# A change to a kernel

A Trainium2 kernel in raw Bass. Each change is traced through the code before it is run; then its result is given, and at the end why.

## The inputs

From the reference program:

~~~python
kernel_name = 'mk_prb_d1_jaxref_r8_b8db9f'
~~~

The reference program's inputs, by name, type and shape:

~~~text
L0_attn_x: float32 [4, 512, 256]
L0_attn_Wq: float32 [256, 256]
L0_attn_Wk: float32 [256, 16]
L0_attn_Wv: float32 [256, 16]
L0_attn_Wo: float32 [256, 256]
L0_attn_bo: float32 [256]
L0_ffn_router_w: float32 [256, 64]
L0_ffn_router_bias: float32 [64]
L0_ffn_wg: float32 [64, 256, 64]
L0_ffn_wu: float32 [64, 256, 64]
L0_ffn_wd: float32 [64, 64, 256]
L0_ffn_swg: float32 [2, 256, 256]
L0_ffn_swu: float32 [2, 256, 256]
L0_ffn_swd: float32 [2, 256, 256]
~~~

## The kernel

This version passes the check below. Parts that the changes do not touch are left out, as marked.

~~~python
import itertools
from contextlib import ExitStack
import numpy as np
import concourse.bass as bass
from concourse import mybir
B, L, D = 4, 512, 256
H, HD = 16, 16
ROT = HD // 4
WINDOW = 64
ROPE_BASE = 10000.0
MASKED = -1.0e9
E, F, TOPK = 64, 64, 4
S, HS = 2, 256
P = 128
NT = B * L // P
TPB = L // P
NC = D // P
QB = P // WINDOW
NBLK = NT * TOPK + E - 1
NQK = (H + 1) * HD
NPROJ = NQK + HD + E
FC = S * HS // P
QPARTS = (0, 0, 0, 1, 1, 2)
KPARTS = (0, 1, 2, 0, 1, 0)
SROWS = len(QPARTS) * HD
MROWS = 2
GT = 2
WE = 2 * NC * F
EPS = 1e-5
def layout_constants():
# ... lines 31 to 33 left out
    part = np.arange(P)
    rows = lambda a: np.ascontiguousarray(a.reshape(TPB, P, ROT).transpose(1, 0, 2).reshape(P, TPB * ROT))
    f32 = {
# ... lines 37 to 39 left out
        "ends": np.tile(P * np.arange(E), (P, 1)),
# ... lines 41 to 45 left out
    first = band & (j[None, :] >= WINDOW)
# ... lines 47 to 63 left out
SEMAPHORES = (
    "x0 x1 x2 x3 c32 router wproj c16 bias scattered wsh wshd wo v1_0 v1_1 v1_2 v1_3 placed0 placed1 bo aT_stored0 aT_stored1 "
    "w0 w1 w2 w3 w4 w5 w6 w7 wdn aT_back0 aT_back1 aT_back2 aT_back3 acc0 acc1 acc2 acc3 xrow0 xrow1 xrow2 xrow3 xrow4 xrow5 xrow6 xrow7 y0 y1 y2 y3 y4 y5 out "
    "x_T logits proj q_T k_T by_query max_T by_key weighted o_T a_T shared projected g_T up down "
# ... lines 68 to 75 stand in the diff
    for n, w in widths.items():
        r[n] = t[:, o:o + w]
        o += w
    return r
# ... lines 80 to 82 left out
    def take(self, n, dt=mybir.dt.float32):
        wide = dt in (mybir.dt.float32, mybir.dt.int32, mybir.dt.uint32)
        words = n if wide else n // 2
        v = self.t[:, self.o:self.o + words]
        self.o += words
        assert self.o <= self.t.shape[1], (self.o, self.t.shape)
        return v if dt == mybir.dt.float32 else v.bitcast(dt)
def build(nc, x, Wq, Wk, Wv, Wo, bo, router_w, router_bias, wg, wu, wd, swg, swu, swd, c32, c16, w32, w16, out):
# ... lines 91 to 97 left out
    psum = ctx.enter_context(nc.psum_tensor("bank", [P, 8 * 512], f32))
    bank = [psum[:, i * 512:(i + 1) * 512] for i in range(8)]
    cf, cb = sb("cf", [P, c32.shape[1]]), sb("cb", [P, c16.shape[1]], bf16)
# ... lines 101 to 103 left out
    xall = sb("xall", [P, NT * TOPK * D])
    spare = sb("spare", [P, 4864])
    bias_sb = sb("bias_sb", [P, E])
    pos_f = sb("pos_f", [P, NT, TOPK])
    slot_i, y_row = sb("slot_i", [P, NT, TOPK], i32), sb("y_row", [P, NT, TOPK], i32)
    gate = sb("gate", [P, NT, TOPK])
    wslice = sb("wslice", [1, 3, P], i32)
# ... lines 111 to 115 left out
    k32, k16 = columns(cf, w32), columns(cb, w16)
    ident, identb = k32["ident"], k16["identb"]
    sm = Region(small)
    stats = sm.take(TPB * 6).rearrange("p (t s) -> p t s", s=6)
    mv = sm.take(NT * 2).rearrange("p (t s) -> p t s", s=2)
    var, rstd, newt = sm.take(NT), sm.take(NT), sm.take(NT)
# ... lines 122 to 128 stand in the diff
    diag, onesf = brow[:, 0:P], brow[:, P:2 * P]
    EG = 8
    GW = EG * WE
    x_b = x.rearrange("b (t p) d -> b p t d", p=P)
    xio = Region(wall[:, 6 * GW:])
    x_in = [xio.take(TPB * D).rearrange("p (t d) -> p t d", d=D) for _ in range(B)]
    early = Region(spare)
    x_n = [early.take(TPB * D).rearrange("p (t d) -> p t d", d=D) for _ in range(B)]
    ar = Region(xall)
    qk = ar.take(NT * NQK).rearrange("p (t h d) -> p t h d", h=H + 1, d=HD)
    ktok = ar.take(NT * (SROWS + MROWS), bf16).rearrange("p (t n) -> p t n", t=NT)
    krope = [ar.take(TPB * ROT).rearrange("p (t d) -> p t d", d=ROT) for _ in range(4)]
    krest = [ar.take(TPB * HD).rearrange("p (t d) -> p t d", d=HD) for _ in range(2)]
    wproj = ar.take(NC * NPROJ).rearrange("p (c n) -> p c n", c=NC)
    qtok = [ar.take(H * SROWS, bf16).rearrange("p (h c d) -> p h c d", h=H, d=HD) for _ in range(2)]
# ... lines 144 to 150 stand in the diff
    probs = [ar.take(H * WINDOW) for _ in range(2)]
    oT = ar.take(4 * P).rearrange("p (g n) -> p g n", g=4)
    a_tok = ar.take(D)
    maxf = [ar.take(H) for _ in range(2)]
    negmax = [ar.take(MROWS * H, bf16).rearrange("p (m n) -> p m n", m=MROWS) for _ in range(2)]
    negmaxT = [ar.take(P, bf16) for _ in range(2)]
    rden = ar.take(H)
# ... lines 158 to 161 left out
    member = rt.take(NT * E, bf16).rearrange("p (t e) -> p t e", e=E)
    product = rt.take(NT * E).rearrange("p (t e) -> p t e", e=E)
    expo = biased
    NX, NB, NY, NW = 8, 3, 6, 4
# ... lines 166 to 177 left out
    GN = GT * P
# ... lines 179 to 186 left out
    hs = [af.take(FC * GN).rearrange("p (k n) -> p k n", k=FC) for _ in range(2)]
    th, ah = [af.take(GN) for _ in range(2)], [af.take(GN) for _ in range(2)]
    yk = wall[:, 0:NT * TOPK * D].rearrange("p (t k d) -> p t k d", t=NT, k=TOPK)
    out_t = out.rearrange("b (t p) d -> (b t) p d", p=P)
    small_bank = bank[6]
    small16 = small_bank[:, :].bitcast(bf16)
    rows = lambda w: w.rearrange("(p c) n -> p c n", c=NC)
    PER_T = QB * 2
    LOADS = {"wproj": 3 * 16, "wsh": 2 * S * 16, "wo": 4 * 16, "w": 2 * NC * 16, "wdn": E // EG * 16}
    XT = lambda T: (T + 1) * PER_T
    last_fill = 1 + 2
    def shared_units():
        for g in range(NT // GT + 1):
            for k in range(FC):
                if g < NT // GT:
                    yield "hidden", g * FC + k
# ... lines 203 to 215 stand in the diff
    N_Y_ACT = sum(not on_dve(i) for i in range(NBLK))
    def y_copied(i):
        done = sum(on_dve(j) == on_dve(i) for j in range(i + 1))
        return (s["y_out_dve"] if on_dve(i) else s["y_out"]), done
    y_bank = lambda i: bank[5 + i % 2][:, 0:D]
    def tensor(pe):
        small_reader, wide_reader = [], []
        def wide_free():
            for sem, n in wide_reader[-1]:
                pe.wait_ge(sem, n)
        def small_free():
            if small_reader:
                sem, n = small_reader[-1]
                pe.wait_ge(sem, n)
        def transpose_x(T):
# ... lines 231 to 237 stand in the diff
            pe.transpose(bank[T % 2][:, P:2 * P], x_n[b][:, t, 1::NC], ident).then_inc(s["x_T"], 1)
        def logits(T):
            if T == 0:
                pe.wait_ge(s["router"], 16)
            pe.wait_ge(s["xT_out"], T + 1)
            for c in range(NC):
                ins = pe.matmul(bank[2 + T // 8][:, T % 8 * E:(T % 8 + 1) * E], xnT[:, c, T * P:(T + 1) * P],
                                wproj[:, c, NQK + HD:], start=c == 0, stop=c == NC - 1)
            ins.then_inc(s["logits"], 1)
        def project(T):
            if T == 0:
                pe.wait_ge(s["wproj"], LOADS["wproj"])
            if T == 4:
                pe.wait_ge(s["proj_qk"], 2)
                pe.wait_ge(s["proj_v"], 2)
            if T == 5:
                pe.wait_ge(s["proj_qk"], 4)
                pe.wait_ge(s["proj_v"], 4)
            if T > 5:
                wide_free()
            for c in range(NC):
                ins = pe.matmul(proj_bank(T)[:, 0:NQK + HD], xnT[:, c, T * P:(T + 1) * P], wproj[:, c, 0:NQK + HD],
                                start=c == 0, stop=c == NC - 1)
            ins.then_inc(s["proj"], 1)
            if T >= 5:
                wide_reader.append(((s["proj_qk"], T + 1), (s["proj_v"], T + 1)))
        def stack(T, i):
            if T == 0 and i == 0:
# ... lines 266 to 282 stand in the diff
            if w == 0:
                pe.wait_ge(s["k_out"], T + 1)
                pe.wait_ge(s["q_out"], 2 * T + 2)
            n = PER_T * T + 2 * w
            if n:
                pe.wait_ge(s["max"], n)
            m = k16["mask_first" if t == 0 and w == 0 else "mask"].unsqueeze(1).to_broadcast([P, 4, P])
            for e in range(2):
                pe.matmul(bank[e][:, :].rearrange("p (g n) -> p g n", g=4), identb, m, start=True, stop=False,
                          skip_group_check=True)
# ... lines 293 to 299 stand in the diff
            pe.wait_ge(s["mpart"], 2 * T + 2)
            small_free()
            pe.transpose(small16[0:MROWS * H, 0:P], negmax[T % 2].rearrange("p m n -> p (m n)"),
                         identb).then_inc(s["max_T"], 1)
            small_reader.append((s["max_out"], T + 1))
        def scores(T, w):
            b, t = divmod(T, TPB)
            at = t * P + w * WINDOW
            if w == 0:
                pe.wait_ge(s[f"placed{T % 2}"], (T // 2 + 1) * MROWS * 16)
# ... lines 310 to 312 left out
                pe.wait_ge(s["logit"], 2)
            for e in range(2):
                n = PER_T * T + 2 * w + e
                if n >= 2:
# ... lines 317 to 323 stand in the diff
            pe.wait_ge(s["exp"], 2 * n + 2)
            if w == 1:
                v = v0[:, T, :]
            else:
                v = v1[:, T, :]
                if T % TPB == 0:
# ... lines 330 to 335 stand in the diff
            ins.then_inc(s["weighted"], 1)
        def tokens(T):
            pe.wait_ge(s["o_out"], T + 1)
            small_free()
            for g in range(4):
                ins = pe.transpose(small_bank[:, g * P:(g + 1) * P], oT[:, g, :], ident)
            ins.then_inc(s["o_T"], 1)
            small_reader.append((s["a_tok"], T + 1))
        def attention(T):
            pe.wait_ge(s["a_tok"], T + 1)
            for c in range(NC):
                ins = pe.transpose(small_bank[:, c * P:(c + 1) * P], a_tok[:, c * P:(c + 1) * P], ident)
# ... lines 348 to 378 stand in the diff
            wide_reader.append(((s["wslice"], 1),))
            yield
        def shared():
            banks = [bank[i] for i in (0, 4, 7, 1, 2)]
            reader = [None] * len(banks)
            for n, (kind, i) in enumerate(shared_units()):
# ... lines 385 to 388 left out
                if kind == "hidden":
                    g, k = divmod(i, FC)
                    ex, f0 = divmod(k * P, HS)
                    if i == 0:
                        pe.wait_ge(s["wsh"], LOADS["wsh"])
                    for half in range(2):
                        for c in range(NC):
                            ins = pe.matmul(o[:, half * GN:(half + 1) * GN], wsh[:, c, half, ex, f0:f0 + P],
# ... lines 397 to 399 left out
                else:
# ... lines 401 to 409 left out
                    for k in range(FC):
                        ins = pe.matmul(o[:, 0:D], hs[T // GT % 2][:, k, t * P:(t + 1) * P], wshd[:, k, :], start=False,
# ... lines 412 to 414 left out
        def turn(b):
# ... lines 416 to 421 left out
            for c in range(NC):
                ins = pe.transpose(o[:, c * P:(c + 1) * P], xrow[b % NX][:, c::NC], ident)
# ... lines 424 to 430 left out
        def up(i):
# ... lines 432 to 438 left out
            for c in range(NC):
                ins = pe.matmul(bank[1 + i % NB][:, 0:P], wcur[i % NW][:, c * 2 * F:(c + 1) * 2 * F],
# ... lines 441 to 446 left out
        def down(i):
            if i == 0:
                pe.wait_ge(s["aT"], NT)
                pe.wait_ge(s["o_out"], NT)
                pe.wait_ge(s["wdn"], LOADS["wdn"])
# ... lines 452 to 455 left out
            o = pe.snap(down_reg[i // 4 % 2][i % 4], min_val=0, max_val=(E // 2 - 1) * D)
            pe.matmul(y_bank(i), hT[i % NB], wdn[:, bass.ds(o, D)], start=True, stop=True).then_inc(s["down"], 1)
        for T in range(NT):
# ... lines 459 to 473 stand in the diff
        for T in range(NT + 2):
            steps = route_at(T)
# ... lines 476 to 481 stand in the diff
                scores(T - 1, 0)
            for _ in range(steps[0]):
                next(route, None)
            if T < NT:
# ... lines 486 to 499 stand in the diff
                next(route, None)
# ... lines 501 to 509 stand in the diff
            for _ in range(steps[3] + steps[4]):
                next(route, None)
        for _ in route:
            pass
# ... lines 514 to 523 left out
            find_block(i + 1)
        pe.wait_ge(s["q_out"], 2 * NT)
        shared()
# ... lines 527 to 538 stand in the diff
            act.activation(newt[:, ts], var[:, ts], ACT.Sqrt).then_inc(s["root"], 1)
        def copy_xT(T):
            act.wait_ge(s["x_T"], T + 1)
            act.activation(xnT[:, :, T * P:(T + 1) * P], bank[T % 2][:, 0:D].rearrange("p (c n) -> p c n", c=NC),
                           ACT.Copy).then_inc(s["xT_out"], 1)
        def copy_qk(T):
            act.wait_ge(s["proj"], T + 1)
            act.activation(qk[:, T].rearrange("p h d -> p (h d)"), proj_bank(T)[:, 0:NQK], ACT.Copy).then_inc(s["proj_qk"], 1)
        def copy_logits(i):
# ... lines 548 to 575 stand in the diff
            for e in range(2):
                if n >= 2 and e == 0:
                    act.wait_ge(s["weighted"], n - 1)
                act.wait_ge(s["by_key"], 2 * n + e + 1)
                act.activation(probs[n % 2][:, e * 512:(e + 1) * 512], bank[2 + e][:, :], ACT.Exp).then_inc(s["exp"], 1)
        def output(T):
            act.wait_ge(s["weighted"], QB * T + 2)
            if T:
                act.wait_ge(s["o_T"], T)
            act.activation(oT.rearrange("p g (w q) -> p w g q", w=QB),
                           bank[5][:, :].rearrange("p (w g q) -> p w g q", w=QB, g=4), ACT.Copy).then_inc(s["o_out"], 1)
        def attention(T):
# ... lines 588 to 590 left out
            act.activation(aTb[T % 2], small_bank[:, 0:D].rearrange("p (c n) -> p c n", c=NC), ACT.Copy).then_inc(s["aT"], 1)
        def routing():
            for _ in range(SLOTS_AT + 2):
                yield
            act.wait_ge(s["shifted"], 1)
            act.activation(expo, expo, ACT.Exp).then_inc(s["expo"], 1)
            yield
        def shared():
            banks = [bank[i] for i in (0, 4, 7, 1, 2)]
            for n, (kind, i) in enumerate(shared_units()):
                if kind == "hidden":
                    act.wait_ge(s["shared"], i + 1)
                    if i >= 2:
                        act.wait_ge(s["ah"], i - 1)
# ... lines 605 to 611 stand in the diff
                act.wait_ge(s["by_key"], XT(NT - 1))
                act.wait_ge(s["weighted"], QB * NT)
                act.wait_ge(s["a_T"], NT)
            act.wait_ge(s["g_T"], b + 1)
            act.activation(xall[:, b * D:(b + 1) * D], bank[7 * (b % 2)][:, 0:D], ACT.Copy).then_inc(s["gT_out"], 1)
        def silu(i):
# ... lines 618 to 620 left out
            act.activation(sg[i % NB][0:F], bank[1 + i % NB][0:F, 0:P], ACT.Silu).then_inc(s["silu"], 1)
        def copy_y(i):
# ... lines 623 to 625 left out
            if i >= NY:
                act.wait_ge(s[f"y{i % NY}"], i // NY * 16)
            act.activation(yb[i % NY], y_bank(i), ACT.Copy).then_inc(s["y_out"], 1)
# ... lines 629 to 652 stand in the diff
        for _ in range(FIRST_STEPS):
# ... lines 654 to 676 stand in the diff
                copy_qk(T + PROJECT)
            if T >= NT:
                for b in range(2 * (T - NT), 2 * (T - NT) + 2):
# ... lines 680 to 682 left out
        for _ in route:
# ... lines 684 to 692 left out
    def vector(dve):
# ... lines 694 to 698 left out
        def moments(b):
            dve.wait_ge(s[f"x{b}"], 16)
            for t in range(TPB):
                dve.bn_stats(stats[:, t, :], x_in[b][:, t, :]).then_inc(s["stats"], 1)
            for t in range(TPB):
                dve.wait_ge(s["stats"], b * TPB + t + 1)
                dve.bn_aggr(mv[:, b * TPB + t, :], stats[:, t, :]).then_inc(s["moments"], 1)
        def variance(n):
            ts = slice(NORM[n][0] * TPB, (NORM[n][-1] + 1) * TPB)
            dve.wait_ge(s["moments"], ts.stop)
            dve.tensor_scalar(var[:, ts], mv[:, ts, 1], EPS, None, ALU.add).then_inc(s["var"], 1)
        def scale(n):
            ts = slice(NORM[n][0] * TPB, (NORM[n][-1] + 1) * TPB)
            dve.wait_ge(s["root"], n + 1)
            rs(dve.reciprocal(rstd[:, ts], newt[:, ts]))
            rs(dve.tensor_tensor(newt[:, ts], rstd[:, ts], rstd[:, ts], ALU.mult))
            rs(dve.tensor_tensor(newt[:, ts], newt[:, ts], var[:, ts], ALU.mult))
            rs(dve.tensor_scalar(newt[:, ts], newt[:, ts], -0.5, 1.5, ALU.mult, ALU.add))
# ... lines 717 to 723 stand in the diff
        def copy_v(T):
            dve.wait_ge(s["proj_qk"], T + 1)
            dve.tensor_copy(v0[:, T, 0:HD], proj_bank(T)[:, NQK:NQK + HD]).then_inc(s["proj_v"], 1)
        def stack(T):
            b, t = divmod(T, TPB)
            dve.wait_ge(s["k_T"], T + 1)
            if t == 0 and b >= 2:
# ... lines 731 to 736 stand in the diff
                dve.tensor_reduce(maxf[T % 2][:, w * 8 + 4 * e:w * 8 + 4 * e + 4],
                                  bank[e][:, :].rearrange("p (g n) -> p g n", g=4), AX.X, ALU.max,
                                  negate=True).then_inc(s["max"], 1)
        def split(T):
            m, f = negmax[T % 2], maxf[T % 2]
            dve.wait_ge(s["max"], XT(T))
            if T >= 2:
                dve.wait_ge(s["max_T"], T - 1)
            dve.tensor_copy(m[:, 0, :], f).then_inc(s["mpart"], 1)
            dve.wait_ge(s["mpart"], 2 * T + 1)
            dve.tensor_tensor(m[:, 1, :], f, m[:, 0, :], ALU.subtract).then_inc(s["mpart"], 1)
# ... lines 748 to 751 left out
            dve.tensor_copy(negmaxT[T % 2][0:MROWS * H, :], small16[0:MROWS * H, 0:P]).then_inc(s["max_out"], 1)
# ... lines 753 to 762 left out
        def chain(ins):
            route_n[0] += 1
            ins.then_inc(s["route"], 1)
            dve.wait_ge(s["route"], route_n[0])
        over_tiles = lambda v: v.unsqueeze(1).to_broadcast([P, NT, E])
        over_k = lambda v: v.unsqueeze(2).to_broadcast([P, NT, TOPK])
        def routing():
# ... lines 770 to 779 left out
            for t in range(NT):
                ins = dve.max(top8[:, t, :], biased[:, t, :])
# ... lines 782 to 784 left out
            for t in range(NT):
                ins = dve.max_index(arg8[:, t, :], top8[:, t, :], biased[:, t, :])
# ... lines 787 to 790 left out
            for k in range(TOPK):
                chain(dve.tensor_tensor(onehot[:, k], over_tiles(k16["ramp"][:, 0:E]),
                                        pick[:, k, :].unsqueeze(2).to_broadcast([P, NT, E]), ALU.is_equal))
                yield
            chain(dve.tensor_tensor(member, onehot[:, 0], onehot[:, 1], ALU.add))
            chain(dve.tensor_tensor(member, member, onehot[:, 2], ALU.add))
# ... lines 797 to 813 stand in the diff
                chain(dve.tensor_tensor(product, onehot[:, k], biased, ALU.mult))
                yield
                chain(dve.tensor_reduce(pos_f[:, :, k], product, AX.X, ALU.add))
                yield
            dve.tensor_copy(slot_i[:, :, :], pos_f[:, :, :]).then_inc(s["slots"], 1)
            chain(dve.scalar_tensor_tensor(y_row[:, :, :].rearrange("p t k -> p k t"), pick, float(P),
                                           pos_f[:, :, :].rearrange("p t k -> p k t"), ALU.mult, ALU.add))
            chain(dve.scalar_tensor_tensor(ends, ends, 1.0, k32["ends"], ALU.max, ALU.add))
# ... lines 822 to 825 left out
            dve.memset(onesf, 1.0).then_inc(s["diag"], 1)
# ... lines 827 to 837 left out
            dve.tensor_scalar(wslice[0:1, 2, :], diag[0:1, :], float(D), None, ALU.mult).then_inc(s["wslice"], 1)
# ... lines 839 to 857 left out
            dve.tensor_tensor(gate[:, :, :], gate[:, :, :], over_k(emax), ALU.mult).then_inc(s["gate"], 1)
        def hidden(i):
# ... lines 860 to 863 left out
            for half in (slice(0, F), slice(F, P)):
                ins = dve.scalar_tensor_tensor(hT[i % NB][half], u, halfmask[half, i:i + 1], sg[i % NB][0:F],
# ... lines 866 to 873 left out
            dve.tensor_copy(yb[i % NY], y_bank(i)).then_inc(s["y_out_dve"], 1)
# ... lines 875 to 883 left out
                    dve.scalar_tensor_tensor(ah[i % 2], th[i % 2], 1.0, o[:, 0:GN], ALU.add, ALU.mult).then_inc(s["ah"], 1)
# ... lines 885 to 893 left out
                    dve.tensor_tensor(acc[:, T, :], acc[:, T, :], o[:, 0:D], ALU.add).then_inc(s["based"], 1)
# ... lines 895 to 897 left out
        def sum_up(T):
# ... lines 899 to 902 left out
            for k in range(TOPK):
                if T == NT - 1:
                    dve.wait_ge(s[f"last_fetched{k}"], 16)
                if k:
                    dve.wait_ge(s["sum"], TOPK * T + k)
                dve.scalar_tensor_tensor(a, yk[:, T, k, :], gate[:, T, k:k + 1], a, ALU.mult,
                                         ALU.add).then_inc(s["sum"], 1)
        moments(0)
        variance(0)
        moments(1)
        scale(0)
        normalize(0, 0)
# ... lines 915 to 957 stand in the diff
        for _ in route:
            pass
        for i in range(NBLK):
# ... lines 961 to 966 left out
    def gpsimd(pool):
        pool.memset(v0[:, :, :], 1.0).then_inc(s["v_fill"], 1)
        pool.memset(v1[:, :, :], 1.0).then_inc(s["v_fill"], 1)
        pool.wait_ge(s["v_fill"], 2)
        pool.memset(v1[0:WINDOW, :, 0:HD], 0.0).then_inc(s["v_fill"], 1)
# ... lines 972 to 976 left out
        def prep(ins):
# ... lines 978 to 980 left out
        def prepare_k(b):
# ... lines 982 to 999 left out
            prep(pool.tensor_copy(parts[:, :, 1:5:3, :], twice(krest[0])))
            prep(pool.tensor_tensor(krest[1], krest[0], parts[:, :, 1, :], ALU.subtract))
            pool.tensor_copy(parts[:, :, 2, :], krest[1]).then_inc(s["k_split"], 1)
# ... lines 1003 to 1028 stand in the diff
                    pool.indirect_dma_start(out=xs_d, out_offset=bass.IndirectOffsetOnAxis(ap=slot_i[:, T, k:k + 1], axis=0),
                                            in_=x_n[b][:, t, :], in_offset=None).then_inc(s["scattered"], 16)
                    yield
        expert_reg = [ctx.enter_context(pool.register(f"expert{i}")) for i in range(4)]
        def pick_weights(i):
            if i == 0:
                pool.wait_ge(s["wslice"], 1)
                pool.wait_ge(s["scattered"], NT * TOPK * 16)
            if i < E and i % EG == 0:
                pool.wait_ge(s[f"w{i // EG}"], LOADS["w"])
            if i >= NW:
                pool.wait_ge(s["up"], i - NW + 1)
            if i % 4 == 0:
# ... lines 1042 to 1078 stand in the diff
        for i in range(NBLK):
            pick_weights(i)
        pool.wait_ge(s["weights"], NBLK)
        for i in range(NBLK - NY, NBLK):
# ... lines 1083 to 1085 left out
        for T in range(NT):
            for k in range(TOPK):
# ... lines 1088 to 1090 left out
                if k % 2:
# ... lines 1092 to 1094 left out
                    pool.tensor_tensor(acc[:, T, cols], acc[:, T, cols], bo_sb[:, cols], ALU.add).then_inc(s["begun"], 1)
    def sync(sp):
        for b in range(B):
            sp.dma_start(x_in[b], x_b[b]).then_inc(s[f"x{b}"], 16)
        def load_experts(groups):
            for i in groups:
                es = slice(i * EG, (i + 1) * EG)
                for g, w in enumerate((wg, wu)):
                    src = w[es].rearrange("e (p c) f -> p c e f", c=NC)
                    for c in range(NC):
# ... lines 1105 to 1112 stand in the diff
        def load_v1(b):
            ts = slice(b * TPB, (b + 1) * TPB)
            sp.wait_ge(s["proj_v"], (b + 1) * TPB)
            sp.dma_start(v1[WINDOW:P, ts, 0:HD], v0[0:WINDOW, ts, 0:HD]).then_inc(s[f"v1_{b}"], 16)
            sp.dma_start(v1[0:WINDOW, b * TPB + 1:(b + 1) * TPB, 0:HD],
                         v0[WINDOW:P, b * TPB:(b + 1) * TPB - 1, 0:HD]).then_inc(s[f"v1_{b}"], 16)
        def load_down():
            for j in range(0, E // 2, EG):
                for h in range(2):
                    e = h * E // 2 + j
                    sp.dma_start(wdn_v[h * F:(h + 1) * F, j:j + EG], wd[e:e + EG].rearrange("j f d -> f j d")).then_inc(s["wdn"], 16)
# ... lines 1124 to 1133 stand in the diff
            sp.dma_start(aT_d[T], aTb[T % 2].rearrange("p c n -> p (c n)")).then_inc(s[f"aT_stored{T % 2}"], 16)
        def load_block(b):
            if b == 0:
                sp.wait_ge(s["scattered"], NT * TOPK * 16)
                sp.wait_ge(s["gate"], 1)
# ... lines 1139 to 1146 stand in the diff
        for T in range(NT + 2):
            if T == DOWN_AT:
                sp.wait_ge(s["gate"], 1)
                loads = load_down()
# ... lines 1151 to 1180 left out
        late = load_late()
# ... lines 1182 to 1190 left out
        for _ in late:
# ... lines 1192 to 1199 left out
        for T in range(NT):
# ... lines 1201 to 1214 left out
    (w32, c32), (w16, c16) = layout_constants()
# ... lines 1216 to 1223 left out
~~~

## The check

Each version is built for the chip and then run in the instruction-level simulator with its race detector on. The run must end, and the outputs must be finite and agree with the reference within bounds. A version can fail by a data race, a semaphore race, a deadlock, NaN or inf, wrong values, a read of memory that it has not written, or a refusal by the build. The simulator fills memory that was never written with NaN and refuses most reads of bytes that still belong to an earlier tile.

## Change 1, to the kernel above

~~~diff
--- before.py
+++ after.py
@@ -68,8 +68,8 @@
     "totals ranked expert_row "
     "root xT_out logit proj_qk expo q_part q_out exp o_out aT th gT_out silu y_out "
     "stats moments var scaled rs normed proj_v biased route member totals_read rank_read slots "
-    "diag wslice shifted gate k_out max mpart max_out rden a_tok ah hs h y_out_dve based sum "
-    "v_fill fill normed_pool prep roped k_split q_left weights begun "
+    "q_left_late diag wslice shifted gate k_out max mpart max_out rden a_tok ah hs h y_out_dve based sum "
+    "v_fill fill prep roped k_split q_left weights begun "
 ).split() + [f"fetched{T}" for T in range(NT - 1)] + [f"last_fetched{k}" for k in range(TOPK)]
 def columns(t, widths):
     r, o = {}, 0
@@ -122,7 +122,8 @@
     top8 = sm.take(NT * 8).rearrange("p (t k) -> p t k", k=8)
     arg8 = sm.take(NT * 8, u32).rearrange("p (t k) -> p t k", k=8)
     pick = sm.take(TOPK * NT, bf16).rearrange("p (k t) -> p k t", k=TOPK)
-    total, ends, starts, cmp = sm.take(E), sm.take(E), sm.take(E), sm.take(E)
+    total, ends, starts, cmp = sm.take(E), sm.take(E), sm.take(2 * E), sm.take(E)
+    starts = starts.rearrange("p (i e) -> p i e", i=2)
     blk_expert, unread = sm.take(1), sm.take(1)
     esum, emax = sm.take(NT), sm.take(NT)
     brow = sm.take(2 * P)
@@ -144,7 +145,8 @@
     rope = [ar.take(H * 2 * ROT).rearrange("p (h i d) -> p h i d", h=H, i=2) for _ in range(2)]
     rest = [ar.take(H * HD).rearrange("p (h d) -> p h d", d=HD) for _ in range(2)]
     SCORES_AT = ar.o // D
-    qS = ar.take(2 * H * P, bf16).rearrange("p (a w h q) -> p a w h q", a=2, w=QB, h=H)
+    NQ = 3
+    qS = ar.take(NQ * H * P, bf16).rearrange("p (a w h q) -> p a w h q", a=NQ, w=QB, h=H)
     kS = ar.take(2 * (WINDOW + L), bf16).rearrange("p (a n) -> p a n", a=2)
     v0 = ar.take(NT * 32).rearrange("p (t d) -> p t d", d=32)
     v1 = ar.take(NT * 32).rearrange("p (t d) -> p t d", d=32)
@@ -203,13 +205,15 @@
                 if g and k % 2:
                     yield "project", (g - 1) * GT + k // 2
     FIRST = 4
-    FIRST_STEPS, ROUTE = 5, ((1, 1, 1, 1, 1), (3, 2, 2, 2, 2), (1, 1, 1, 1, 1))
+    FIRST_STEPS, ROUTE = 5, ((2, 0, 1, 1, 1), (3, 2, 2, 1, 1), (2, 1, 1, 1, 1))
     route_at = lambda T: ROUTE[T] if T < len(ROUTE) else (1, 0, 1, 0, 0)
     MEMBERS_AT, SLOTS_AT = 10, 22
     NORM = ((0,), (1,), (2, 3))
-    def normed(T):
-        b, t = divmod(T, TPB)
-        return (s["normed"], 2 * b + t + 1) if t < 2 else (s["normed_pool"], 2 * b + t - 1)
+    LEFT_LATE = 5
+    def left(T, part):
+        if T < LEFT_LATE:
+            return s["q_left"], 2 * T + part + 1
+        return s["q_left_late"], 2 * (T - LEFT_LATE) + part + 1
     PROJECT = 6
     proj_bank = lambda T: bank[(4, 5, 6, 7, 5)[T] if T < 5 else 7]
     on_dve = lambda i: i < XB and i % 3 == 2
@@ -231,7 +235,7 @@
             b, t = divmod(T, TPB)
             if T == 0:
                 pe.wait_ge(s["c32"], 16)
-            pe.wait_ge(*normed(T))
+            pe.wait_ge(s["normed"], T + 1)
             if T >= 2:
                 pe.wait_ge(s["xT_out"], T - 1)
             pe.transpose(bank[T % 2][:, 0:P], x_n[b][:, t, 0::NC], ident)
@@ -266,17 +270,17 @@
                 pe.wait_ge(s["c16"], 16)
             if i == 0:
                 pe.wait_ge(s["q_part"], 3 * T + 3)
-                pe.wait_ge(s["k_split"], T // TPB + 1)
             if T or i:
                 pe.wait_ge(s["q_out"], 2 * T + i)
             o = bank[4][:, :].bitcast(bf16).rearrange("p (h n) -> p h n", n=P)
             for h in range(8):
                 ins = pe.transpose(o[0:SROWS, h, :], qtok[T % 2][:, 8 * i + h, :, :].rearrange("p c d -> p (c d)"), identb)
             ins.then_inc(s["q_T"], 1)
-            if i == 0:
-                small_free()
-                pe.transpose(small16[0:SROWS + MROWS, 0:P], ktok[:, T, :], identb).then_inc(s["k_T"], 1)
-                small_reader.append((s["k_out"], T + 1))
+        def stack_k(T):
+            pe.wait_ge(s["k_split"], T // TPB + 1)
+            small_free()
+            pe.transpose(small16[0:SROWS + MROWS, 0:P], ktok[:, T, :], identb).then_inc(s["k_T"], 1)
+            small_reader.append((s["k_out"], T + 1))
         def maxima(T, w):
             b, t = divmod(T, TPB)
             at = t * P + w * WINDOW
@@ -293,7 +297,7 @@
                 for g in range(4):
                     h = 2 * (4 * e + g)
                     ins = pe.matmul(bank[e][:, g * P:(g + 1) * P],
-                                    qS[0:SROWS, T % 2, w, h:h + 2, :].rearrange("p g q -> p (g q)"),
+                                    qS[0:SROWS, T % NQ, w, h:h + 2, :].rearrange("p g q -> p (g q)"),
                                     kS[0:SROWS, b % 2, at:at + P], start=False, stop=True, skip_group_check=True)
                 ins.then_inc(s["by_query"], 1)
         def place(T):
@@ -317,7 +321,7 @@
                     pe.wait_ge(s["exp"], n - 1)
                 pe.matmul(bank[2 + e][:, :], m, k16["spread"], start=True, stop=False)
                 pe.matmul(bank[2 + e][:, :].rearrange("p (g q) -> p g q", g=8), kS[0:SROWS + MROWS, b % 2, at:at + P],
-                          qS[0:SROWS + MROWS, T % 2, w, 8 * e:8 * e + 8, :], start=False,
+                          qS[0:SROWS + MROWS, T % NQ, w, 8 * e:8 * e + 8, :], start=False,
                           stop=True).then_inc(s["by_key"], 1)
         def weigh(T, w):
             n = QB * T + w
@@ -330,6 +334,8 @@
                     pe.wait_ge(s[f"v1_{T // TPB}"], 32)
                 if T:
                     pe.wait_ge(s["o_out"], T)
+                else:
+                    pe.wait_ge(s["rank_read"], 2)
             for j in range(4):
                 ins = pe.matmul(bank[5][32 * j:32 * j + 32, w * 256:(w + 1) * 256], v,
                                 probs[n % 2][:, j * 256:(j + 1) * 256], start=True, stop=True)
@@ -348,31 +354,32 @@
             ins.then_inc(s["a_T"], 1)
             small_reader.append((s["aT"], T + 1))
         def rank(i):
-            wide_free()
-            ranks = bank[7][:, :].rearrange("p (t e) -> p t e", e=E)
+            ranks = bank[7 - 2 * i][:, :].rearrange("p (t e) -> p t e", e=E)
             pe.matmul(ranks, k16["before"], member[:, 8 * i:8 * i + 8, :], start=True, stop=False, skip_group_check=True)
-            for t in range(8 * i + 7):
-                first = max(t + 1 - 8 * i, 0)
-                ins = pe.matmul(ranks[:, first:, :], k16["ones"], member[:, t, :].unsqueeze(1).to_broadcast([P, 8 - first, E]),
-                                start=False, stop=t == 8 * i + 6, skip_group_check=True)
+            for t in range(7):
+                ins = pe.matmul(ranks[:, t + 1:, :], k16["ones"],
+                                member[:, 8 * i + t, :].unsqueeze(1).to_broadcast([P, 7 - t, E]),
+                                start=False, stop=t == 6, skip_group_check=True)
             ins.then_inc(s["ranked"], 1)
-            wide_reader.append(((s["rank_read"], i + 1),))
         def routing():
-            for _ in range(MEMBERS_AT - 1):
+            for _ in range(MEMBERS_AT):
                 yield
             pe.wait_ge(s["member"], 1)
             small_free()
-            for t in range(NT):
-                ins = pe.matmul(small_bank[:, 0:E], k16["ones"], member[:, t, :], start=t == 0, stop=t == NT - 1)
+            for i in range(2):
+                for t in range(8):
+                    ins = pe.matmul(small_bank[:, i * E:(i + 1) * E], k16["ones"], member[:, 8 * i + t, :],
+                                    start=t == 0, stop=t == 7)
             ins.then_inc(s["totals"], 1)
             small_reader.append((s["totals_read"], 1))
-            rank(0)
+            wide_free()
+            pe.wait_ge(s["proj_v"], 5)
+            for i in range(2):
+                rank(i)
+            wide_reader.append(((s["rank_read"], 1),))
+            for _ in range(SLOTS_AT - MEMBERS_AT - 1):
+                yield
             yield
-            yield
-            rank(1)
-            yield
-            for _ in range(SLOTS_AT - MEMBERS_AT - 3):
-                yield
             wide_free()
             pe.wait_ge(s["diag"], 1)
             pe.matmul(bank[7][:, 0:P], onesf, diag, start=True, stop=True).then_inc(s["expert_row"], 1)
@@ -459,15 +466,20 @@
             transpose_x(T)
             if T >= 1:
                 logits(T - 1)
-            if 2 <= T < 6:
-                project(T - 2)
+            if T == 2:
+                project(0)
+            if T == 8:
+                project(1)
         logits(NT - 1)
-        project(4)
-        project(5)
-        pe.wait_ge(s["proj_qk"], 4)
-        pe.wait_ge(s["proj_v"], 4)
-        stack(0, 0)
+        for T in range(2, PROJECT):
+            project(T)
+            if T == 3:
+                pe.wait_ge(s["proj_qk"], 1)
+                pe.wait_ge(s["proj_v"], 1)
+                stack(0, 0)
         stack(0, 1)
+        stack_k(0)
+        stack_k(1)
         route = routing()
         for _ in range(FIRST_STEPS):
             next(route)
@@ -476,6 +488,8 @@
             last = 0 < T <= NT
             if T < NT:
                 maxima(T, 0)
+            if T + 1 < NT:
+                stack(T + 1, 0)
             if T > 1:
                 tokens(T - 2)
             if last:
@@ -486,14 +500,12 @@
                 maxima(T, 1)
             if T > 1:
                 attention(T - 2)
+            if T + 1 < NT:
+                stack(T + 1, 1)
             if last:
                 scores(T - 1, 1)
             for _ in range(steps[1]):
                 next(route, None)
-            if T + 1 < NT:
-                stack(T + 1, 0)
-            if last:
-                weigh(T - 1, 0)
             if T < NT:
                 place(T)
             for _ in range(steps[2]):
@@ -501,9 +513,10 @@
             if T + PROJECT < NT:
                 project(T + PROJECT)
             if last:
+                weigh(T - 1, 0)
                 weigh(T - 1, 1)
-            if T + 1 < NT:
-                stack(T + 1, 1)
+            if T + 2 < NT:
+                stack_k(T + 2)
             if T >= NT:
                 for b in range(2 * (T - NT), 2 * (T - NT) + 2):
                     turn(b)
@@ -527,12 +540,6 @@
     def scalar(act):
         act.dma_start(cf[:, :], c32).then_inc(s["c32"], 16)
         act.dma_start(wproj[:, :, NQK + HD:], rows(router_w)).then_inc(s["router"], 16)
-        col = 0
-        for w, n in ((Wq, H * HD), (Wk, HD), (Wv, HD)):
-            act.dma_start(wproj[:, :, col:col + n], rows(w)).then_inc(s["wproj"], 16)
-            col += n
-        act.dma_start(cb[:, :].bitcast(mybir.dt.uint16), c16).then_inc(s["c16"], 16)
-        act.dma_start(bias_sb[:, :], router_bias.partition_broadcast(P)).then_inc(s["bias"], 16)
         def root(n):
             ts = slice(NORM[n][0] * TPB, (NORM[n][-1] + 1) * TPB)
             act.wait_ge(s["var"], n + 1)
@@ -548,28 +555,24 @@
             act.wait_ge(s["biased"], i + 1)
             act.activation(logit[:, 8 * i:8 * i + 8, :], bank[2 + i][:, :].rearrange("p (t e) -> p t e", e=E),
                            ACT.Copy).then_inc(s["logit"], 1)
-        def rotate(T):
+        def cast(T, part):
             q, qt = qk[:, T, 0:H, :], qtok[T % 2]
-            if T >= 2:
-                act.wait_ge(s["q_T"], 2 * (T - 2) + 2)
-            for part in range(3):
-                yield
-                n, first = QPARTS.count(part), QPARTS.index(part)
-                if part == 0:
-                    act.wait_ge(s["roped"], T + 1)
-                else:
-                    act.wait_ge(s["q_left"], 2 * T + part)
-                source = q if part == 0 else rest[part - 1]
-                act.activation(qt[:, :, first:first + n, :], source.unsqueeze(2).to_broadcast([P, H, n, HD]),
-                               ACT.Copy).then_inc(s["q_part"], 1)
-                if part < 2:
-                    yield
+            n, first = QPARTS.count(part), QPARTS.index(part)
+            if part == 0:
+                if T >= 2:
+                    act.wait_ge(s["q_T"], 2 * (T - 2) + 2)
+                act.wait_ge(s["roped"], T + 1)
+            else:
+                act.wait_ge(*left(T, part - 1))
+            source = q if part == 0 else rest[part - 1]
+            act.activation(qt[:, :, first:first + n, :], source.unsqueeze(2).to_broadcast([P, H, n, HD]),
+                           ACT.Copy).then_inc(s["q_part"], 1)
         def stack(T, i):
             act.wait_ge(s["q_T"], 2 * T + i + 1)
-            if T >= 2 and i == 0:
-                act.wait_ge(s["by_key"], XT(T - 2))
+            if T >= NQ and i == 0:
+                act.wait_ge(s["by_key"], XT(T - NQ))
             o = bank[4][:, :].bitcast(bf16).rearrange("p (h n) -> p h n", n=P)
-            act.activation(qS[0:SROWS, T % 2, :, 8 * i:8 * i + 8, :],
+            act.activation(qS[0:SROWS, T % NQ, :, 8 * i:8 * i + 8, :],
                            o[0:SROWS].rearrange("p h (w q) -> p w h q", w=QB), ACT.Copy).then_inc(s["q_out"], 1)
         def scores(T, w):
             n = QB * T + w
@@ -605,7 +608,7 @@
                     act.activation(th[i % 2], banks[n % len(banks)][:, 0:GN], ACT.Tanh, scale=0.5).then_inc(s["th"], 1)
         def turn(b):
             if b == 0:
-                act.wait_ge(s["q_left"], 2 * NT)
+                act.wait_ge(s["q_left_late"], 2 * (NT - LEFT_LATE))
                 act.wait_ge(s["q_part"], 3 * NT)
                 act.wait_ge(s["k_T"], NT)
             elif b == SCORES_AT:
@@ -629,24 +632,30 @@
         act.wait_ge(s["v_fill"], 3)
         act.activation(unread, v0[:, 0, 0:1], ACT.Sqrt)
         root(0)
-        ahead = itertools.chain(rotate(0), rotate(1))
-        next(ahead)
         for T in range(NT):
             copy_xT(T)
             if T == 1:
                 root(1)
             if T == 5:
                 root(2)
-            if 3 <= T < 7:
-                copy_qk(T - 3)
+            if T == 3:
+                copy_qk(0)
             if T == 9:
-                next(ahead)
-        for T in range(4, PROJECT):
-            copy_qk(T)
-        for _ in ahead:
-            pass
+                copy_qk(1)
+            if T == 11:
+                cast(0, 0)
+        act.activation(unread, var[:, 0:1], ACT.Exp)
+        copy_qk(2)
+        copy_qk(3)
+        cast(0, 1)
+        cast(0, 2)
+        cast(1, 0)
+        copy_qk(4)
         stack(0, 0)
+        cast(1, 1)
+        copy_qk(5)
         stack(0, 1)
+        cast(1, 2)
         for i in range(2):
             copy_logits(i)
         route = routing()
@@ -654,23 +663,22 @@
             next(route)
         for T in range(NT + 2):
             last = 0 < T <= NT
-            turning = rotate(T + 2) if T + 2 < NT else iter(())
-            next(turning, None)
-            next(turning, None)
+            if T + 1 < NT:
+                stack(T + 1, 0)
+            if T + 2 < NT:
+                cast(T + 2, 0)
             if last:
                 scores(T - 1, 0)
             if T > 1:
                 attention(T - 2)
-            next(turning, None)
-            next(turning, None)
+            if T + 2 < NT:
+                cast(T + 2, 1)
+            if T + 1 < NT:
+                stack(T + 1, 1)
             if last:
                 scores(T - 1, 1)
-            if T + 1 < NT:
-                stack(T + 1, 0)
-            next(turning, None)
-            next(turning, None)
-            if T + 1 < NT:
-                stack(T + 1, 1)
+            if T + 2 < NT:
+                cast(T + 2, 2)
             if last:
                 output(T - 1)
             if T + PROJECT < NT:
@@ -717,7 +725,7 @@
             dve.tensor_tensor(rstd[:, ts], rstd[:, ts], newt[:, ts], ALU.mult).then_inc(s["scaled"], 1)
         def normalize(b, n):
             dve.wait_ge(s["scaled"], n + 1)
-            for t in range(2):
+            for t in range(TPB):
                 T = b * TPB + t
                 dve.tensor_scalar(x_n[b][:, t, :], x_in[b][:, t, :], mv[:, T, 0:1], rstd[:, T:T + 1],
                                   ALU.subtract, ALU.mult).then_inc(s["normed"], 1)
@@ -731,6 +739,13 @@
                 dve.wait_ge(s["by_key"], XT((b - 1) * TPB - 1))
             dve.tensor_copy(kS[0:SROWS + MROWS, b % 2, WINDOW + t * P:WINDOW + (t + 1) * P],
                             small16[0:SROWS + MROWS, 0:P]).then_inc(s["k_out"], 1)
+        def leave(T, part):
+            q, qt = qk[:, T, 0:H, :], qtok[T % 2]
+            dve.wait_ge(s["q_part"], 3 * T + part + 1)
+            if part:
+                dve.wait_ge(s["q_left_late"], 2 * (T - LEFT_LATE) + 1)
+            dve.tensor_tensor(rest[part], q if part == 0 else rest[0], qt[:, :, QPARTS.index(part), :],
+                              ALU.subtract).then_inc(s["q_left_late"], 1)
         def maxima(T, w):
             for e in range(2):
                 dve.wait_ge(s["by_query"], PER_T * T + 2 * w + e + 1)
@@ -797,17 +812,20 @@
             dve.tensor_tensor(member, member, onehot[:, 3], ALU.add).then_inc(s["member"], 1)
             yield
             dve.wait_ge(s["totals"], 1)
-            dve.tensor_copy(total, small_bank[:, 0:E]).then_inc(s["totals_read"], 1)
+            dve.tensor_copy(starts, small_bank[:, 0:2 * E].rearrange("p (i e) -> p i e", i=2)).then_inc(s["totals_read"], 1)
             dve.wait_ge(s["totals_read"], 1)
-            chain(dve.memset(cmp, 1.0))
+            dve.memset(cmp, 1.0)
+            chain(dve.tensor_tensor(total, starts[:, 0, :], starts[:, 1, :], ALU.add))
             chain(dve.tensor_tensor_scan(ends, cmp, total, 0.0, ALU.mult, ALU.add))
-            chain(dve.tensor_tensor(starts, ends, total, ALU.subtract))
+            chain(dve.tensor_tensor(total, ends, total, ALU.subtract))
+            chain(dve.tensor_tensor(starts[:, 1, :], starts[:, 0, :], total, ALU.add))
+            chain(dve.tensor_copy(starts[:, 0, :], total))
             yield
             for i in range(2):
-                ranks = bank[7][:, :].rearrange("p (t e) -> p t e", e=E)
+                ranks = bank[7 - 2 * i][:, :].rearrange("p (t e) -> p t e", e=E)
                 dve.wait_ge(s["ranked"], i + 1)
                 dve.tensor_tensor(biased[:, 8 * i:8 * i + 8, :], ranks,
-                                  starts.unsqueeze(1).to_broadcast([P, 8, E]), ALU.add).then_inc(s["rank_read"], 1)
+                                  starts[:, i, :].unsqueeze(1).to_broadcast([P, 8, E]), ALU.add).then_inc(s["rank_read"], 1)
                 yield
             dve.wait_ge(s["rank_read"], 2)
             for k in range(TOPK):
@@ -915,43 +933,48 @@
         variance(1)
         moments(2)
         scale(1)
+        normalize(1, 1)
         moments(3)
         variance(2)
-        normalize(1, 1)
         scale(2)
         normalize(2, 2)
         normalize(3, 2)
-        for T in range(4):
-            copy_v(T)
         route = routing()
-        for _ in range(FIRST_STEPS):
-            next(route)
-        for T in range(4, PROJECT):
-            copy_v(T)
+        next(route)
+        copy_v(0)
+        copy_v(1)
+        next(route)
+        next(route)
+        copy_v(2)
+        copy_v(3)
+        next(route)
         stack(0)
+        next(route)
+        copy_v(4)
+        copy_v(5)
         for T in range(NT + 2):
             steps = route_at(T)
+            if T + 1 < NT:
+                stack(T + 1)
             if T < NT:
                 maxima(T, 0)
             if T > 1:
                 tokens(T - 2)
             for _ in range(steps[0]):
                 next(route, None)
+            late = LEFT_LATE <= T + 2 < NT
+            if late:
+                leave(T + 2, 0)
             if T < NT:
                 maxima(T, 1)
-            if T < NT:
                 split(T)
             for _ in range(steps[1]):
                 next(route, None)
-            if T + 1 < NT:
-                stack(T + 1)
+            if late:
+                leave(T + 2, 1)
             if T < NT:
                 place(T)
-            for _ in range(steps[2]):
-                next(route, None)
-            for _ in range(steps[3]):
-                next(route, None)
-            for _ in range(steps[4]):
+            for _ in range(sum(steps[2:])):
                 next(route, None)
             if T + PROJECT < NT:
                 copy_v(T + PROJECT)
@@ -1003,26 +1026,26 @@
         def rotate(T):
             t = T % TPB
             pool.wait_ge(s["proj_qk"], T + 1)
-            q, qt = qk[:, T, 0:H, :], qtok[T % 2]
+            q = qk[:, T, 0:H, :]
             x12 = q[:, :, 0:2 * ROT].rearrange("p h (i d) -> p h i d", i=2)
             over = lambda v: v[:, t * ROT:(t + 1) * ROT].unsqueeze(1).unsqueeze(1).to_broadcast([P, H, 2, ROT])
+            if T:
+                pool.wait_ge(s["roped"], T)
             pool.tensor_tensor(rope[0], x12, over(k32["cos"]), ALU.mult)
             prep(pool.tensor_tensor(rope[1], x12, over(k32["sin"]), ALU.mult))
             pool.tensor_tensor(x12[:, :, 0], rope[0][:, :, 0], rope[1][:, :, 1], ALU.subtract)
             pool.tensor_tensor(x12[:, :, 1], rope[0][:, :, 1], rope[1][:, :, 0], ALU.add).then_inc(s["roped"], 1)
-            yield
+        def leave(T, part):
+            q, qt = qk[:, T, 0:H, :], qtok[T % 2]
             pool.wait_ge(s["roped"], T + 1)
-            for part in range(2):
-                pool.wait_ge(s["q_part"], 3 * T + part + 1)
-                if part:
-                    pool.wait_ge(s["q_left"], 2 * T + 1)
-                pool.tensor_tensor(rest[part], q if part == 0 else rest[0], qt[:, :, QPARTS.index(part), :],
-                                   ALU.subtract).then_inc(s["q_left"], 1)
-                yield
+            pool.wait_ge(s["q_part"], 3 * T + part + 1)
+            if part:
+                pool.wait_ge(s["q_left"], 2 * T + 1)
+            pool.tensor_tensor(rest[part], q if part == 0 else rest[0], qt[:, :, QPARTS.index(part), :],
+                               ALU.subtract).then_inc(s["q_left"], 1)
         def scatter():
             pool.wait_ge(s["slots"], 1)
-            pool.wait_ge(s["normed"], NT // 2)
-            pool.wait_ge(s["normed_pool"], NT // 2)
+            pool.wait_ge(s["normed"], NT)
             for T in range(NT):
                 b, t = divmod(T, TPB)
                 for k in range(TOPK):
@@ -1042,37 +1065,28 @@
                 pool.load(expert_reg, wslice[0:1, 0, i:i + 4])
             o = pool.snap(expert_reg[i % 4], min_val=0, max_val=(E - 1) * WE)
             pool.tensor_copy(wcur[i % NW], wall[:, bass.ds(o, WE)]).then_inc(s["weights"], 1)
-        def normalize(b, n):
-            pool.wait_ge(s["scaled"], n + 1)
-            for t in range(2, TPB):
-                T = b * TPB + t
-                pool.tensor_scalar(x_n[b][:, t, :], x_in[b][:, t, :], mv[:, T, 0:1], rstd[:, T:T + 1],
-                                   ALU.subtract, ALU.mult).then_inc(s["normed_pool"], 1)
         pool.wait_ge(s["c32"], 16)
-        normalize(0, 0)
-        normalize(1, 1)
-        first = rotate(0)
-        next(first)
-        normalize(2, 2)
-        normalize(3, 2)
+        rotate(0)
+        rotate(1)
+        leave(0, 0)
+        leave(0, 1)
         prepare_k(0)
-        for _ in first:
-            pass
-        for _ in rotate(1):
-            pass
-        slots = iter(())
+        for part in range(2):
+            leave(1, part)
+        rotate(2)
+        slots = scatter()
         for T in range(NT + 2):
-            if T == 3:
-                slots = scatter()
+            if 3 <= T < NT:
+                pool.wait_ge(s["by_query"], XT(T - 1))
+            if T + 3 < NT:
+                rotate(T + 3)
             if T % TPB == 2 and T + 2 < NT:
                 prepare_k(T // TPB + 1)
-            turning = rotate(T + 2) if T + 2 < NT else iter(())
-            if T + 2 >= NT and T < NT:
-                pool.wait_ge(s["by_query"], XT(T - 1))
-            for i in range(3):
-                next(turning, None)
-                next(slots, None)
-                if i < 2:
+            if T + 2 < LEFT_LATE:
+                for part in range(2):
+                    leave(T + 2, part)
+            if T >= 2:
+                for _ in range(2 if T == 2 else 5):
                     next(slots, None)
         for _ in slots:
             pass
@@ -1105,8 +1119,12 @@
                         n = (2 * c + g) * F
                         sp.dma_start(wall_v[:, es, n:n + F], src[:, c]).then_inc(s[f"w{i}"], 16)
                         yield
-        sp.wait_ge(s["wproj"], LOADS["wproj"])
-        sp.wait_ge(s["c16"], 16)
+        col = 0
+        for w, n in ((Wq, H * HD), (Wk, HD), (Wv, HD)):
+            sp.dma_start(wproj[:, :, col:col + n], rows(w)).then_inc(s["wproj"], 16)
+            col += n
+        sp.dma_start(cb[:, :].bitcast(mybir.dt.uint16), c16).then_inc(s["c16"], 16)
+        sp.dma_start(bias_sb[:, :], router_bias.partition_broadcast(P)).then_inc(s["bias"], 16)
         for _ in load_experts(range(4)):
             pass
         sp.wait_ge(s["v_fill"], 3)
@@ -1124,10 +1142,10 @@
                     yield
         def place(T):
             sp.wait_ge(s["max_out"], T + 1)
-            if T >= 2:
-                sp.wait_ge(s["by_key"], XT(T - 2))
+            if T >= NQ:
+                sp.wait_ge(s["by_key"], XT(T - NQ))
             for i in range(MROWS):
-                dst = qS[SROWS + i:SROWS + i + 1, T % 2, :, :, :].rearrange("o w (g i) q -> o (w g) (i q)", i=2)
+                dst = qS[SROWS + i:SROWS + i + 1, T % NQ, :, :, :].rearrange("o w (g i) q -> o (w g) (i q)", i=2)
                 sp.dma_start(dst, negmaxT[T % 2][i * H:(i + 1) * H, :]).then_inc(s[f"placed{T % 2}"], 16)
         def store_aT(T):
             sp.wait_ge(s["aT"], T + 1)
@@ -1139,8 +1157,7 @@
             if b >= NX:
                 sp.wait_ge(s["g_T"], b - NX + 1)
             sp.dma_start(xrow[b % NX], xs_d[b * P:(b + 1) * P, :]).then_inc(s[f"xrow{b % NX}"], 16)
-        sp.wait_ge(s["normed"], NT // 2)
-        sp.wait_ge(s["normed_pool"], NT // 2)
+        sp.wait_ge(s["normed"], NT)
         load_v1(0)
         loads = load_experts(range(4, EG))
         DOWN_AT = 10
~~~

### Trace

1. The diff, in order.
 - Semaphores: `normed_pool` goes and `q_left_late` comes, so the count is unchanged.
 - `starts` grows to `[P, 2, E]`, 64 words more in `small`.
 - `qS` grows from 2 to `NQ = 3` copies in `xall`.
 - `ROUTE` changes and `left()` replaces `normed()`.
 - PE: `normed` wait, `stack_k` split off, `rank` on banks 7 and 5, `totals` as two halves, new loop order.
 - ACT: weight loads move to SP, `cast` replaces `rotate`, an Exp preload is added.
 - DVE: normalizes all tiles, gains `leave`, new start arithmetic.
 - Pool: `rotate`/`leave` split, `normalize` gone, scatter pacing.
 - SP: three projection weights, `c16`, `bias`; `place` and the waits on `normed`.

2. Space in `xall`, 16384 words. qk 4352, ktok 784, krope 64, krest 128, wproj 704, qtok 1536, rope 256, rest 512: 8336. Then qS 3 × 1024, kS 576, v0 512, v1 512, probs 2048, oT 512, a_tok 256, maxf 32, negmax 32, negmaxT 128, rden 16: 16032, which fits. `SCORES_AT` is 8336 // 256 = 32. The size of `small` is left out; its printed takes rise from 938 to 1002 words.

3. Prologue cycle? PE runs `project(0)` at T=2 and `project(1)` at T=8; ACT copies them at 3 and 9. DVE issues `normalize(1, 1)` before `variance(2)`, so `root(2)`, after `copy_xT(5)`, has normed 6 available. After the logits, PE runs projects 2 and 3, then waits proj_qk 1 and proj_v 1 (bank 4 read) and q_part 3 for `stack(0, 0)`. ACT runs copy_qk(2), copy_qk(3), cast(0,1), cast(0,2); Pool needs only proj_qk 2 before `leave(0, 0)`. `project(4)` waits for 2 copies in bank 5, `project(5)` for 4 in bank 7. DVE reaches copy_v(3) before its `stack(0)`, which waits for the later `stack_k(0)`. No cycle.

4. Is `rest` overwritten too soon? It has one buffer per part. `leave(T+1, 0)` waits `q_part` 3(T+1)+1, the end of `cast(T+1, 0)`. ACT issues it after `cast(T, 2)`, which waited `left(T, 1)`; ScalarE is strict FIFO by the Trainium skill's TensorE page. So both reads of `rest[0]` for T are done. At the hand-over, DVE `leave(5, 0)` waits q_part 16, beyond `cast(4, 2)` at 15, and that cast waited q_left 10. `left(5, 0)` asks q_left_late 1 and `left(15, 1)` asks 22, the value ACT `turn(0)` awaits. DVE's missing `roped` wait is covered: `cast(T, 0)` waited roped T+1.

5. `qtok[T%2]`: `cast(T+2, 0)` waits q_T 2T+2, issued after q_part 3T+3, hence after both leaves of T. `rope` is shared too, and `rotate` waits `roped >= T` before writing it. These close.

6. Could the third `qS` copy break `placed0/1`, which still alternate by two? SP now waits by_key XT(T-3), not XT(T-2). `place(T)` also needs max_out T+1, whose source is PE `place(T)`. PE issues that after `scores(T-1, 0)`, so after passing the `placed` wait of T-2 on the same semaphore. ACT `stack(T, 0)` waits XT(T-3), which frees slot T % 3; maxima of T-3 precede those scores on PE. No increment can meet the wrong wait.

7. Rank banks. Five first steps plus (2,0,1,1,1) make 10; PE's eleventh call, in T=1 after `scores(0, 0)`, waits `member`. Its `wide_free` covers `project(6)` in bank 7, and `proj_v` 5 covers `project(4)` in bank 5. `weigh(0, 0)` writes bank 5 later in T=1 and waits `rank_read` 2. `project(7)` in bank 7 waits rank_read 1. DVE's `rank_read` comes from its own routing, which needs nothing from `weigh`. The earlier part of that generator is left out, but step numbering by `MEMBERS_AT` puts the two reads at calls 12 and 13. The totals write two groups in one bank: the second start clears bits, not data, by the PSUM page, and the first group is complete.

8. Are the new starts right? `starts[0]`, `starts[1]` hold half totals; `total` becomes their sum, `ends` the scan, `total` the exclusive start. Then `starts[1]` = first-half count + start, and `starts[0]` = start. Rank(1) counts only tiles 8 to 15, so the half count belongs exactly there. The unchained `memset(cmp)` precedes the chained add on VectorE's strict FIFO, and that wait stands before the scan. Later uses of `total` or `starts` in left-out lines are not judged.

9. Main-loop cycle, middle T=5. PE: maxima(5,0), stack(6,0), tokens(3), scores(4,0), maxima(5,1), attention(3), stack(6,1), scores(4,1), place(5), project(11), weigh(4), stack_k(7). ACT: stack(6,0), cast(7,0), scores(4,0), attention(3), cast(7,1), stack(6,1), scores(4,1), cast(7,2), output(4), copy_qk(11). cast(7,0) needs roped 8 from Pool's iteration 4. cast(7,1) needs DVE leave(7,0), which follows maxima(5,0) and tokens(3); both are fed by PE earlier. DVE leave(7,1) needs cast(7,1), ahead of which ACT wants attention(3), and PE issues that without DVE place(5). stack(7,0) in iteration 6 finds cast(7,2). It turns over. At T=15 nothing is stacked or cast.

10. Does Pool's scatter wait stall it? Pool waits `slots` in iteration 2 after rotate(5) and leave(4). DVE reaches step 22 in T=2 after split(2), with `late` first true at T=3. So DVE asks nothing of Pool's iteration 3 before `slots`. PE's expert-row matmul is call 23, after place(2), whose inputs precede it. Scatter then does 2 plus 5 per trip, 64 by T=15.

11. Small bank: per iteration PE uses tokens, attention, place, stack_k; DVE reads stack(T+1) first from the previous trip's `stack_k(T+1)`. At T=1, totals wait k_out 3 from DVE `stack(2)`, issued at that trip's start. Orders match.

12. Moved loads: `project(0)` waits wproj 48 and `stack(0, 0)` waits c16. `x_in` lies from group 6, so early expert loads do not touch it, and later ones wait normed 16. The Exp preload reads `var`, already awaited by `root(0)`; its write of `unread` follows the Sqrt through x_T, which depends on xT_out.

13. Forecast: no fault survives. The riskiest new access is `weigh(0, 0)` writing bank 5 where rank(1) was read, closed by `pe.wait_ge(s["rank_read"], 2)`. What remains is in unprinted lines: `small`'s size and later readers of `total`. A pass is expected.

Verdict before the run: it passes the check (chance of passing: 82 in 100).

### Result

The version passed the check. It also gave the right result on a Trainium2 chip.

## Why change 1 passed

A near version failed with a data race:

~~~text
RaceCondition: Single-core race (core 0)
WRITE(xall) without proper synchronization with prior op READ(xall) which is PE instruction #73, but this WRITE is only synchronized with PE instructions through #72.
Prior Instruction I-761 :  PE Matmult wait:S[s_q_part]>=3 out=[dt.bfloat16@bank_set+4096:[[8192, 96], [1, 128]]] in=[dt.bfloat16@cb_set:[[1536, 128], [1, 128]], dt.bfloat16@xall_set+12064:[[32768, 128], [1, 96]]] start_tensor_calc=True stop_tensor_calc=True is_transpose=True tile_size=(128, 128) tile_position=(0, 0) 
[cut]
~~~

From that version to this one:

~~~diff
--- before.py
+++ after.py
@@ -649,12 +649,12 @@
         copy_qk(3)
         cast(0, 1)
+        cast(0, 2)
         cast(1, 0)
-        cast(0, 2)
         copy_qk(4)
+        stack(0, 0)
         cast(1, 1)
-        stack(0, 0)
         copy_qk(5)
+        stack(0, 1)
         cast(1, 2)
-        stack(0, 1)
         for i in range(2):
             copy_logits(i)
@@ -1070,9 +1070,9 @@
         rotate(1)
         leave(0, 0)
+        leave(0, 1)
         prepare_k(0)
-        leave(0, 1)
-        leave(1, 0)
+        for part in range(2):
+            leave(1, part)
         rotate(2)
-        leave(1, 1)
         slots = scatter()
         for T in range(NT + 2):
~~~

The easiest place to break is the count on `q_part`. `stack(0, 0)` waits `pe.wait_ge(s["q_part"], 3 * T + 3)`, so 3 at T=0. A bare count names no cast: 3 means "all of tile 0" only if ScalarE runs `cast(0, 0)`, `cast(0, 1)`, `cast(0, 2)` before `cast(1, 0)`. The passing version prints that order in the prologue, and its main loop runs parts 0, 1, 2 of each tile in turn. This rule comes from the code.

The near version had `cast(1, 0)` before `cast(0, 2)`. The third increment then came from `cast(1, 0)`, so the tensor engine could read `qtok[0]` while `cast(0, 2)` had yet to write its last part.

The message fits. Its prior read is a transpose with `wait:S[s_q_part]>=3`, 96 wide (`SROWS`), at `xall_set+12064`. That is twice 6032 words, the start of `qtok[0]`, and its output offset 4096 is bank 4. The message does not name the writer; by the code it is `cast(0, 2)`, the only write to `qtok[0]` that no wait orders against that transpose. Its own wait, `left(0, 1)`, gives no such order, and the `proj` wait of `copy_qk(3)` before it reaches only `project(3)`, the last of the 32 + 32 + 8 = 72 tensor-engine instructions in front of #73. Putting `cast(0, 2)` back before `cast(1, 0)` removes the early third increment. The other moved lines leave the order of increments on `q_left` and `q_out`, and that of `cast(1, 1)` and `cast(1, 2)` on `q_part`, as it was. What the near version does on a chip: not run.

The trace in hindsight. The pass was decided by steps 3, 4 and 9. Step 4's counts (`cast(4, 2)` at 15, `leave(5, 0)` at 16) rely on casts in tile order, and step 3 lists `cast(0,1)`, `cast(0,2)`. Yet no step asked whether the third increment belongs to tile 0, which is where the near version broke; step 13 named bank 5 instead.

Step 3 is false in "Pool needs only `proj_qk` 2 before `leave(0, 0)`": Pool first waits `c32` 16, and `leave(0, 0)` itself waits `roped` 1 and `q_part` 1. The conclusion stands, since `cast(0, 0)` comes earlier on ScalarE.

Steps 2, 7, 8 and 13 leaned on left-out lines: the size of `small`, the routing's call numbers, later readers of `total`. The pass settles those for this version.

To carry over. When casts or other producers sharing one counting semaphore are reordered, recount which producer makes each awaited value, because a wait such as `3 * T + 3` holds only while the producers run in tile and part order.
